# ScalarE scheduling: explicit activation-table preloads, the gate exponential moved behind the Gelu loop, and the second half of the next pair's q evacuation moved from VectorE to ScalarE

A Trainium2 kernel in raw Bass, reviewed for correctness before it was run.

## The reference

~~~python
import numpy as np
import jax
import jax.numpy as jnp
def _softmax(x, axis=-1):
    return jax.nn.softmax(x, axis=axis)
def _gelu(x):
    return jax.nn.gelu(x, approximate=True)
def _silu(x):
    return jax.nn.silu(x)
def _sigmoid(x):
    return jax.nn.sigmoid(x)
def _layernorm(x, axis=-1, eps=1e-05):
    m = jnp.mean(x, axis=axis, keepdims=True)
    v = jnp.var(x, axis=axis, keepdims=True)
    return (x - m) / jnp.sqrt(v + eps)
def _scatter_add(tgt, idx, src, axis=0):
    return tgt.at[idx].add(src)
def _segment_sum(src, seg, n):
    return jax.ops.segment_sum(src, seg, n)
kernel_name = 'mk_prb_d1_jaxref_r8_f9694c'
def setup_inputs(seed: int=0):
    np.random.seed(seed)
    _w = jnp.asarray
    def _L0_attn_setup():
        import jax, jax.numpy as jnp
        import numpy as np
        B, S, DIM, H, DH = (1, 1024, 256, 32, 64)
        W = 128
        CBS = 64
        NMEM = 4
        SCALE = DH ** (-0.5)
        def rms_norm(x, w):
            eps = jnp.finfo(x.dtype).eps
            return x * jax.lax.rsqrt(jnp.mean(x * x, axis=-1, keepdims=True) + eps) * w
        def local_attention(q, k, v):
            b, h, n, d = q.shape
            nb = n // W
            qb = q.reshape(b, h, nb, W, d)
            kb = k.reshape(b, h, nb, W, d)
            vb = v.reshape(b, h, nb, W, d)
            prev = lambda t: jnp.concatenate([jnp.zeros_like(t[:, :, :1]), t[:, :, :-1]], axis=2)
            kk = jnp.concatenate([prev(kb), kb], axis=3)
            vv = jnp.concatenate([prev(vb), vb], axis=3)
            sim = jnp.einsum('bhnid,bhnjd->bhnij', qb, kk) * SCALE
            qi = jnp.arange(nb)[:, None] * W + jnp.arange(W)[None, :]
            kj = (jnp.arange(nb)[:, None] - 1) * W + jnp.arange(2 * W)[None, :]
            dist = qi[:, :, None] - kj[:, None, :]
            allowed = (dist >= 0) & (dist <= W) & (kj[:, None, :] >= 0)
            sim = jnp.where(allowed[None, None], sim, -jnp.finfo(sim.dtype).max)
            attn = jax.nn.softmax(sim, axis=-1)
            out = jnp.einsum('bhnij,bhnjd->bhnid', attn, vv)
            return out.reshape(b, h, n, d)
        key = jax.random.key(seed)
        ks = jax.random.split(key, 12)
        di = H * DH
        f = lambda k, shape: jax.random.normal(k, shape, jnp.float32) * 0.02
        return dict(inp=jax.random.normal(ks[0], (B, S, DIM), jnp.float32), rms_w=jnp.ones((DIM,), jnp.float32), w_qkv=f(ks[1], (DIM, 3 * di)), k_pos=f(ks[2], (H, CBS, DH)), v_pos=f(ks[3], (H, CBS, DH)), kc_w=f(ks[4], (H, DH, DH, CBS)), kc_b=f(ks[5], (H, DH)), vc_w=f(ks[6], (H, DH, DH, CBS)), vc_b=f(ks[7], (H, DH)), mem_kv=f(ks[8], (2, H, NMEM, DH)), w_comb=f(ks[9], (DIM, 3 * H)), b_comb=jnp.zeros((3 * H,), jnp.float32), w_out=f(ks[10], (di, DIM)))
    _L0_attn_in = _L0_attn_setup()
    def _L0_ffn_setup():
        import jax, jax.numpy as jnp
        import numpy as np
        EPS = 1e-08
        def _bit_quant(w):
            scale = jnp.maximum(jnp.mean(jnp.abs(w)), EPS)
            w_ternary = jnp.clip(jnp.round(w / scale), -1.0, 1.0)
            return w + jax.lax.stop_gradient(w_ternary - w)
        key = jax.random.key(seed)
        k = jax.random.split(key, 5)
        emb, dff = (256, 1024)
        B, S = (4, 256)
        x = jax.random.normal(k[0], (B, S, emb), dtype=jnp.float32)
        w1 = jax.random.normal(k[1], (dff, emb), dtype=jnp.float32) * 0.02
        b1 = jax.random.normal(k[2], (dff,), dtype=jnp.float32) * 0.02
        w2 = jax.random.normal(k[3], (emb, dff), dtype=jnp.float32) * 0.02
        b2 = jax.random.normal(k[4], (emb,), dtype=jnp.float32) * 0.02
        return {'x': x, 'w1': w1, 'b1': b1, 'w2': w2, 'b2': b2}
    _L0_ffn_in = _L0_ffn_setup()
    _d = {'L0_attn_inp': _L0_attn_in['inp'], 'L0_attn_rms_w': _L0_attn_in['rms_w'], 'L0_attn_w_qkv': _L0_attn_in['w_qkv'], 'L0_attn_k_pos': _L0_attn_in['k_pos'], 'L0_attn_v_pos': _L0_attn_in['v_pos'], 'L0_attn_kc_w': _L0_attn_in['kc_w'], 'L0_attn_kc_b': _L0_attn_in['kc_b'], 'L0_attn_vc_w': _L0_attn_in['vc_w'], 'L0_attn_vc_b': _L0_attn_in['vc_b'], 'L0_attn_mem_kv': _L0_attn_in['mem_kv'], 'L0_attn_w_comb': _L0_attn_in['w_comb'], 'L0_attn_b_comb': _L0_attn_in['b_comb'], 'L0_attn_w_out': _L0_attn_in['w_out'], 'L0_ffn_w1': _L0_ffn_in['w1'], 'L0_ffn_b1': _L0_ffn_in['b1'], 'L0_ffn_w2': _L0_ffn_in['w2'], 'L0_ffn_b2': _L0_ffn_in['b2']}
    _x0 = _d['L0_attn_inp']
    _d['L0_attn_inp'] = jax.random.normal(jax.random.fold_in(jax.random.key(seed), 1), (1, 1024, 256), dtype=_x0.dtype)
    del _x0
    return _d
def reference(L0_attn_inp, L0_attn_rms_w, L0_attn_w_qkv, L0_attn_k_pos, L0_attn_v_pos, L0_attn_kc_w, L0_attn_kc_b, L0_attn_vc_w, L0_attn_vc_b, L0_attn_mem_kv, L0_attn_w_comb, L0_attn_b_comb, L0_attn_w_out, L0_ffn_w1, L0_ffn_b1, L0_ffn_w2, L0_ffn_b2):
    def _L0_attn_ref(inp, rms_w, w_qkv, k_pos, v_pos, kc_w, kc_b, vc_w, vc_b, mem_kv, w_comb, b_comb, w_out):
        import jax, jax.numpy as jnp
        import numpy as np
        B, S, DIM, H, DH = (1, 1024, 256, 32, 64)
        W = 128
        CBS = 64
        NMEM = 4
        SCALE = DH ** (-0.5)
        def rms_norm(x, w):
            eps = jnp.finfo(x.dtype).eps
            return x * jax.lax.rsqrt(jnp.mean(x * x, axis=-1, keepdims=True) + eps) * w
        def local_attention(q, k, v):
            b, h, n, d = q.shape
            nb = n // W
            qb = q.reshape(b, h, nb, W, d)
            kb = k.reshape(b, h, nb, W, d)
            vb = v.reshape(b, h, nb, W, d)
            prev = lambda t: jnp.concatenate([jnp.zeros_like(t[:, :, :1]), t[:, :, :-1]], axis=2)
            kk = jnp.concatenate([prev(kb), kb], axis=3)
            vv = jnp.concatenate([prev(vb), vb], axis=3)
            sim = jnp.einsum('bhnid,bhnjd->bhnij', qb, kk) * SCALE
            qi = jnp.arange(nb)[:, None] * W + jnp.arange(W)[None, :]
            kj = (jnp.arange(nb)[:, None] - 1) * W + jnp.arange(2 * W)[None, :]
            dist = qi[:, :, None] - kj[:, None, :]
            allowed = (dist >= 0) & (dist <= W) & (kj[:, None, :] >= 0)
            sim = jnp.where(allowed[None, None], sim, -jnp.finfo(sim.dtype).max)
            attn = jax.nn.softmax(sim, axis=-1)
            out = jnp.einsum('bhnij,bhnjd->bhnid', attn, vv)
            return out.reshape(b, h, n, d)
        b, n, _ = inp.shape
        x = rms_norm(inp, rms_w)
        q, k, v = jnp.split(x @ w_qkv, 3, axis=-1)
        split = lambda t: t.reshape(b, n, H, DH).transpose(0, 2, 1, 3)
        q, k, v = (split(q), split(k), split(v))
        nc = n // CBS
        kb = (k + jnp.tile(k_pos, (1, nc, 1))).reshape(b, H, nc, CBS, DH)
        vb = (v + jnp.tile(v_pos, (1, nc, 1))).reshape(b, H, nc, CBS, DH)
        ck = jnp.einsum('bhnti,hoit->bhno', kb, kc_w) + kc_b[None, :, None, :]
        cv = jnp.einsum('bhnti,hoit->bhno', vb, vc_w) + vc_b[None, :, None, :]
        ck = jnp.concatenate([jnp.broadcast_to(mem_kv[0], (b, H, NMEM, DH)), ck], axis=2)
        cv = jnp.concatenate([jnp.broadcast_to(mem_kv[1], (b, H, NMEM, DH)), cv], axis=2)
        csim = jnp.einsum('bhid,bhjd->bhij', q, ck) * SCALE
        cq_seq = jnp.arange(n)
        ck_seq = (jnp.arange(nc) + 1) * CBS - 1
        ck_seq = jnp.concatenate([jnp.full((NMEM,), -1, ck_seq.dtype), ck_seq])
        cmask = ck_seq[None, :] < cq_seq[:, None]
        csim = jnp.where(cmask[None, None], -jnp.finfo(csim.dtype).max, csim)
        cattn = jax.nn.softmax(csim, axis=-1)
        comp = jnp.einsum('bhij,bhjd->bhid', cattn, cv)
        local = local_attention(q, k, v)
        cw = jax.nn.sigmoid(x @ w_comb + b_comb).reshape(b, n, H, 3).transpose(0, 2, 1, 3)
        out = (cw[..., 0:1] + cw[..., 1:2]) * local + cw[..., 2:3] * comp
        out = out.transpose(0, 2, 1, 3).reshape(b, n, H * DH)
        return out @ w_out
    def _L0_ffn_ref(x, w1, b1, w2, b2):
        import jax, jax.numpy as jnp
        import numpy as np
        EPS = 1e-08
        def _bit_quant(w):
            scale = jnp.maximum(jnp.mean(jnp.abs(w)), EPS)
            w_ternary = jnp.clip(jnp.round(w / scale), -1.0, 1.0)
            return w + jax.lax.stop_gradient(w_ternary - w)
        w1q = _bit_quant(w1)
        w2q = _bit_quant(w2)
        h = jnp.einsum('bsd,fd->bsf', x, w1q) + b1
        h = jax.nn.gelu(h, approximate=False)
        return jnp.einsum('bsf,df->bsd', h, w2q) + b2
    x = L0_attn_inp
    xn = _layernorm(x, axis=-1)
    x = x + _L0_attn_ref(xn, L0_attn_rms_w, L0_attn_w_qkv, L0_attn_k_pos, L0_attn_v_pos, L0_attn_kc_w, L0_attn_kc_b, L0_attn_vc_w, L0_attn_vc_b, L0_attn_mem_kv, L0_attn_w_comb, L0_attn_b_comb, L0_attn_w_out) + _L0_ffn_ref(xn, L0_ffn_w1, L0_ffn_b1, L0_ffn_w2, L0_ffn_b2)
    return x
_drawn_inputs = setup_inputs
def setup_inputs(seed=0):
    import zlib
    import numpy as np
    out = dict(_drawn_inputs(seed))
    spreads = {'L0_attn_rms_w': (1.0, 0.6), 'L0_attn_b_comb': (0.0, 0.8)}
    factors = {'L0_attn_w_qkv': 8.0,
     'L0_attn_k_pos': 200.0,
     'L0_attn_v_pos': 8.0,
     'L0_attn_kc_w': 8.0,
     'L0_attn_kc_b': 200.0,
     'L0_attn_vc_w': 8.0,
     'L0_attn_vc_b': 200.0,
     'L0_attn_w_comb': 8.0,
     'L0_attn_w_out': 8.0,
     'L0_ffn_b1': 50.427,
     'L0_ffn_b2': 200.0}
    for name, (base, spread) in spreads.items():
        noise = np.random.default_rng([zlib.crc32(name.encode()), seed]).standard_normal(out[name].shape)
        drawn = base * np.exp(spread * noise) if base else spread * noise
        out[name] = jnp.asarray(drawn.astype(out[name].dtype))
    for name, factor in factors.items():
        out[name] = (out[name] * factor).astype(out[name].dtype)
    return out
~~~

## The kernel before

This version passed the check below.

Parts that the change does not touch are left out, as marked.

~~~python
from contextlib import ExitStack
import concourse.bass as bass
from concourse import mybir
F32 = mybir.dt.float32
F32R = mybir.dt.float32r
ALU = mybir.AluOpType
ACT = mybir.ActivationFunctionType
AX = mybir.AxisListType
P = 128
S, DIM, H, DH = 1024, 256, 32, 64
W = 128
CBS = 64
NB = S // CBS
T = S // P
KT = DIM // P
NP = H // 2
DFF = 1024
FT = DFF // P
SCALE = DH ** -0.5
NEG = -1e30
LN_EPS, RMS_EPS, Q_EPS = 1e-5, 1.1920929e-07, 1e-8
ROUND = 1.5 * 2 ** 23
PRO_ITEMS = ([f"{n}{j}" for n in ("xr", "pos") for j in range(4)] + ["k0", "k1", "v0", "v1"]
             + [f"xn{j}" for j in range(4)] + ["q0", "q1", "t0", "t1", "g0", "g1"]
             + [f"{n}{j}" for n in ("w1", "w2") for j in range(4)])
FFN_ITEMS = [f"h{g}_{f}" for g in range(2) for f in range(FT)]
FFN_OUT = [f"f{g}_{j}" for g in range(2) for j in range(2)]
ORDER = PRO_ITEMS + [x for g in range(2) for x in FFN_ITEMS[g * FT:(g + 1) * FT] + FFN_OUT[g * 2:g * 2 + 2]]
RING0 = len(ORDER)
PAIR_ITEMS = ["k0", "k1", "v0", "v1", "q0", "q1", "c0", "c1", "t0", "t1"]
RING_PER_PAIR = len(PAIR_ITEMS)
assert RING0 % 2 == 0 and all(int(x[-1]) % 2 == n % 2 for n, x in enumerate(ORDER))
def layer(nc, inp, rms_w, w_qkv, k_pos, v_pos, kc_w, kc_b, vc_w, vc_b, w_comb, b_comb, w_out,
          w1, b1, w2, b2, out):
    with ExitStack() as ctx:
        def sb(name, shape, dtype=F32, at=ctx):
            return at.enter_context(nc.sbuf_tensor(name, shape, dtype))
        def sem(name):
            return ctx.enter_context(nc.semaphore(name))
# ... lines 40 to 59 left out
        kz.append([kqv1[:, 0], kqv1[:, 1]])
        q_T = [sb("q_T0", [P, S]), kqv1[:, 2]]
        v_T = sb("v_T", [P, S])
        v_tok = [sb("v_tok0", [P, T, P]), kqv1[:, 3].rearrange("p (t n) -> p t n", t=T)]
# ... lines 64 to 71 left out
        prob = sb("prob", [P, 4, 2, 2 * W])
        turned_o = sb("turned_o", [P, 2, 2, 4 * P])
        prob_T = turned_o[:, 0].rearrange("p a (c n) -> p a c n", c=4)
        o_T = turned_o[:, 1]
        ncol = sb("ncol", [P, T, 2])
        lsum = sb("lsum", [P, T, 2])
        rinv = sb("rinv", [P, T, 2])
        rloc = sb("rloc", [P, T, 2])
        gate_p = sb("gate_p", [P, 2, T, 2])
        gate = sb("gate", [P, NP, 2, T, 2])
        c_s = sb("c_s", [P, T, 2, NB])
        c_e = sb("c_e", [P, T, 2, NB])
        c_f = sb("c_f", [P, T, 2 * NB])
        c_p = sb("c_p", [P, T, 3, 2 * NB], F32R)
        c_m = sb("c_m", [P, T * 2])
        c_l = sb("c_l", [P, T * 2])
        c_r = sb("c_r", [P, T * 2])
        c_g = sb("c_g", [P, T * 2])
        pc_T = sb("pc_T", [P, S], F32R)
        conv_s = sb("conv_s", [P, P])
        ck_bd = sb("ck_bd", [P, 2 * NB])
        cv_f = sb("cv_f", [P, P])
        cv_bd = sb("cv_bd", [P, P], F32R)
        ident = sb("ident", [P, P])
        sel = sb("sel", [P, 64])
        sel_v = sb("sel_v", [P, 3, 32])
        ones = sb("ones", [P, P])
        mask_l = sb("mask_l", [P, 2, W])
        mask_c = sb("mask_c", [P, T, NB])
        block_m = sb("block_m", [P, 2, DH])
        rms_c = sb("rms_c", [P, KT])
        b1_c = sb("b1_c", [P, FT])
        b2_r = sb("b2_r", [P, DIM])
        bc_r = sb("bc_r", [P, 3 * H])
        wcomb = sb("wcomb", [P, KT, 3 * H])
        stat = sb("stat", [P, 8, T])
        wstat = sb("wstat", [P, 12])
        sig = sb("sig", [P, T, 3 * H])
        xr = xc = xr_xn
        w1_s = raw[:, 0:2048].rearrange("p (j c) -> p j c", j=FT)
        w2_s = raw[:, 2048:4096].rearrange("p (j f) -> p j f", j=2)
        pos_raw = raw[:, 4096:6144].rearrange("p (h d) -> p h d", h=H)
        w_abs = s_neg[:].rearrange("p a b c -> p (a b c)")
        g_f = s_neg[:].rearrange("p a b c -> p (a b c)").rearrange("p (a n) -> p a n", a=2)
        bn = sb("bn", [P, T, 6])
        mv = sb("mv", [P, T, 2])
        bank = [ctx.enter_context(nc.psum_tensor(f"bank{n}", [P, 512], F32)) for n in range(8)]
        ring, p_conv, p_sim, p_pt, p_o, p_y = bank[0:2], bank[2], bank[3:5], bank[5], bank[6], bank[7]
        ck_ps = p_conv[:, 128:160]
        cv_ps = p_conv[0:96, 192:256]
        csim_ps = p_conv[:, 256:512].rearrange("p (b h n) -> p b h n", b=T, h=2)
        x_in = [sem(f"x_in{g}") for g in range(4)]
        rms_in, small_in, w12_in, pos_in = sem("rms_in"), sem("small_in"), sem("w12_in"), sem("pos_in")
        proj_in = [sem(f"proj_in{s}") for s in range(2)]
        conv_in = [sem(f"conv_in{s}") for s in range(2)]
        bias_in = [sem(f"bias_in{s}") for s in range(2)]
        outw_in = [sem(f"outw_in{s}") for s in range(2)]
        consts = sem("consts")
        xr_ready, xn_ready = sem("xr_ready"), sem("xn_ready")
        rt_in, rt_out = sem("rt_in"), sem("rt_out")
        dch = sem("dch")
        pch = sem("pch")
        wabs, wsum, wtot, wq_ready = sem("wabs"), sem("wsum"), sem("wtot"), sem("wq_ready")
        wscale, w2q_ready, b2_added = sem("wscale"), sem("w2q_ready"), sem("b2_added")
        glog, gexp, gates = sem("glog"), sem("gexp"), sem("gates")
        filled = [sem(f"ring_filled{n}") for n in range(2)]
        emptied = [sem(f"ring_emptied{n}") for n in range(2)]
        bd2_ready, bd_ready, conv_done, conv_evac = sem("bd2_ready"), sem("bd_ready"), sem("conv_done"), sem("conv_evac")
        sel_done, ckcv, csim_done = sem("sel_done"), sem("ckcv"), sem("csim_done")
        csim_read, cs_ready, ce_ready, pc_ready = sem("csim_read"), sem("cs_ready"), sem("ce_ready"), sem("pc_ready")
        w_split = sem("w_split")
        xr_T_ready, x_split = sem("xr_T_ready"), sem("x_split")
        xn_h_ready, gh_ready, g_split = sem("xn_h_ready"), sem("gh_ready"), sem("g_split")
        cchain, lchain = sem("cchain"), sem("lchain")
        sim_done, sim_read, exp_done = sem("sim_done"), sem("sim_read"), sem("exp_done")
# ... lines 147 to 150 left out
        FREE_SIM, FREE_EXP, FREE_PT, FREE_PV, FREE_Y, FREE_BANK = 2, 4, 4, 2, 3, 1
        def wait_filled(eng, k):
            eng.wait_ge(filled[k % 2], k // 2 + 1)
        def pro(name):
            return ORDER.index(name)
        class Pair:
            def __init__(self, i, s):
                self.i, self.s, self.p = i, s, i * 2 + s
                self.nxt = None if s == -1 else (1 - s)
                self.nxt_use = i + s
            def ordinal_last(self, name):
                return self.p * (RING_PER_PAIR // 2) + (RING0 // 2 + 1)
            def ordinal(self, name):
                return self.p * (RING_PER_PAIR // 2) + (RING0 // 2 + PAIR_ITEMS.index(name) // 2 + 1)
        def ring_wait_free(pe, b, ordinal):
            pe.wait_ge(emptied[b], ordinal - 1)
        block = ctx.enter_context(nc.Block())
        @block.sync
        def _(sp):
# ... lines 170 to 193 left out
            sp.dma_start(b1_c[:], b1.rearrange("(f p) -> p f", p=P), allow_slow_non_contiguous=True).then_inc(small_in, 16)
            sp.dma_start(b2_r[:], b2.partition_broadcast(P)).then_inc(small_in, 16)
            sp.dma_start(bc_r[:], b_comb.partition_broadcast(P)).then_inc(small_in, 16)
            sp.dma_start(wcomb[:], w_comb.rearrange("(k p) n -> p k n", p=P)).then_inc(small_in, 16)
            load_conv(0, 0)
            sp.wait_ge(consts, 1)
            load_bias(0, 0)
            load_outw(0, 0)
            load_proj(1, 1)
            load_bias(1, 1)
            load_outw(1, 1)
            sp.wait_ge(filled[1], pro("f1_1") // 2 + 1)
            load_conv(1, 1)
            def pair(i, s):
                p = i * 2 + s
                sp.wait_ge(filled[1], p * (RING_PER_PAIR // 2) + (RING0 // 2 - 2))
                load_proj(p + 2, s)
                sp.wait_ge(conv_evac, p + 1)
                load_conv(p + 2, s)
                load_bias(p + 2, s)
                sp.wait_ge(y_done, p * 4 + (FREE_Y + 4))
                load_outw(p + 2, s)
            with sp.Fori(0, NP // 2 - 1) as i:
                pair(i, 0)
                pair(i, 1)
            for m in range(4):
                sp.wait_ge(y_added, 4 * (NP - 1) + m + 1 + FREE_BANK)
                sp.dma_start(out[0, 256 * m:256 * m + 256].rearrange("(b p) c -> p b c", p=P),
                             acc[:, 2 * m:2 * m + 2]).then_inc(stored, 16)
            sp.wait_ge(stored, 64)
        @block.gpsimd
        def _(pool):
            n = [0]
            def link(ins):
                n[0] += 1
                ins.then_inc(pch, 1)
                pool.wait_ge(pch, n[0])
            for s in range(2):
                link(pool.memset(conv_b[s][:], 0.0))
            pool.sem_inc(consts, 1)
            link(pool.memset(ident[:], 0.0))
            link(pool.affine_select(out=ident[:], in_=ident[:], compare_op=ALU.not_equal, fill=1.0, base=0,
                                    pattern=[[-1, P]], channel_multiplier=1))
            pool.sem_inc(consts, 1)
            link(pool.memset(ones[:], 1.0))
            def split_weights(slot, use, q):
                split_high(slot, use, 0)
                split_high(slot, use, 1)
                split_low(slot, q, 0)
                split_low(slot, q, 1)
            def split_high(slot, use, kt):
                if kt == 0:
                    pool.wait_ge(proj_in[slot], (use + 1) * 32)
                    pool.sem_inc(split_begun, 1)
                pool.tensor_copy(out=pw_h[:, kt], in_=proj_w[slot][:, kt]).then_inc(w_split, 1)
            def split_low(slot, q, kt):
                pool.wait_ge(w_split, q * 4 + (kt + 2))
                pool.tensor_tensor(out=pw_l[:, kt], in0=proj_w[slot][:, kt], in1=pw_h[:, kt], op=ALU.subtract).then_inc(w_split, 1)
                if kt == KT - 1:
                    pool.wait_ge(w_split, q * 4 + 4)
            split_weights(0, 0, 0)
            link(pool.memset(kz[0][0][64:128], 0.0))
            link(pool.memset(kz[0][1][0:64], 0.0))
            link(pool.memset(kvb[:], 0.0))
            pool.sem_inc(consts, 1)
            link(pool.memset(mask_l[:], 0.0))
            link(pool.memset(mask_c[:], 0.0))
            link(pool.memset(block_m[:], 1.0))
            link(pool.tensor_tensor(out=sel[:], in0=ident[:, 0:64], in1=ident[:, 64:128], op=ALU.add))
            link(pool.tensor_copy(out=sel_v[:], in_=sel[:, 32:64].unsqueeze(1).broadcast_to([P, 3, 32])))
            link(pool.affine_select(out=mask_l[:, 0], in_=mask_l[:, 0], compare_op=ALU.is_ge, fill=NEG, base=0,
                                    pattern=[[1, W]], channel_multiplier=-1))
            link(pool.affine_select(out=mask_l[:, 1], in_=mask_l[:, 1], compare_op=ALU.is_ge, fill=NEG, base=0,
                                    pattern=[[-1, W]], channel_multiplier=1))
            link(pool.affine_select(out=mask_c[:], in_=mask_c[:], compare_op=ALU.is_ge, fill=NEG, base=CBS - 1,
# ... lines 269 to 276 left out
            link(pool.tensor_copy(out=cv_bd[:], in_=cv_f[:]))
            pool.tensor_copy(out=pc_T[:].rearrange("p (b n) -> p b n", b=T), in_=cv_f[:].unsqueeze(1).broadcast_to([P, T, P])).then_inc(consts, 1)
            pool.sem_inc(sim_read, FREE_SIM)
            pool.sem_inc(exp_done, FREE_EXP)
# ... lines 281 to 307 left out
            build(0, 0, 1)
            pool.wait_ge(filled[1], pro("q1") // 2 + 1)
            split_weights(1, 0, 1)
            for b in range(2):
                pool.wait_ge(filled[b], pro(f"h1_{FT - 2 + b}") // 2 + 1)
            link(pool.memset(kz[1][0][64:128], 0.0))
            link(pool.memset(kz[1][1][0:64], 0.0))
            pool.sem_inc(consts, 1)
            def pair(i, s, prep, split):
                pr = Pair(i, s)
                def scale(b):
                    lo = 0 if b else W
                    pool.wait_ge(r_ready, pr.p * T + (b + 1))
                    pool.tensor_tensor(out=prob[:, b % 4, :, lo:], in0=prob[:, b % 4, :, lo:],
                                       in1=rloc[:, b].unsqueeze(2).broadcast_to([P, 2, 2 * W - lo]), op=ALU.mult).then_inc(p_ready, 1)
                scale(0)
                if prep:
                    pool.wait_ge(conv_done, pr.p + 1)
                    pool.wait_ge(emptied[0], pr.ordinal("k0"))
                    build(pr.p + 1, pr.nxt, 0)
                    pool.wait_ge(emptied[0], pr.ordinal("v0"))
                    build(pr.p + 1, pr.nxt, 1)
                for b in range(1, T):
                    scale(b)
                    if split and b == 2:
                        pool.wait_ge(filled[1], pr.ordinal("q1"))
                    if split and b in (2, 3):
                        split_high(s, i + 1, b - 2)
                    if split and b in (4, 5):
                        split_low(s, pr.p + 2, b - 4)
            with pool.Fori(0, NP // 2 - 1) as i:
                pair(i, 0, True, True)
# ... lines 340 to 343 left out
        def _(pe):
            cnt = [0]
            def item_pro(name, fn):
                k = pro(name)
                if k >= 2:
                    pe.wait_ge(emptied[k % 2], k // 2)
                fn(ring[k % 2]).then_inc(filled[k % 2], 1)
            def tr4(blocks, idn=None):
                def f(ps):
# ... lines 353 to 367 left out
            def conv(slot, t0, t1):
# ... lines 369 to 373 left out
                return last
            pe.wait_ge(consts, 2)
            for kt in range(KT):
                for half in range(2):
# ... lines 378 to 440 left out
            conv(0, 0, CBS).then_inc(conv_done, 1)
            def pair(i, s, prep):
                pr = Pair(i, s)
                p, nx = pr.p, pr.nxt
                def item(name, fn):
                    b = int(name[1])
                    ring_wait_free(pe, b, pr.ordinal(name) if prep else pr.ordinal_last(name))
                    fn(ring[b]).then_inc(filled[b], 1)
                def sim(b):
                    if b == 1:
# ... lines 451 to 453 left out
                    for h in range(2):
                        last = pe.matmul(p_sim[b % 2][:, h * 256 + (0 if b else W):(h + 1) * 256], q_T[s][:, b * P:(b + 1) * P],
                                         kz[s][h][:, lo:(b + 1) * W], start=True, stop=True)
                    last.then_inc(sim_done, 1)
# ... lines 458 to 473 left out
                def comp_out(half):
                    pe.wait_ge(emptied[half], pr.ordinal(f"c{half}") if prep else pr.ordinal_last(f"c{half}"))
                    pe.wait_ge(o_evac, p * 2 + (half + FREE_BANK))
                    pe.matmul(p_o[:], cv_bd[:], pc_T[:, half * 512:half * 512 + 512], start=True, stop=False,
# ... lines 478 to 499 left out
                sim(0)
                if prep:
                    pe.wait_ge(w_split, p * 4 + 8)
                    item("k0", project(1, 0))
                    item("k1", project(1, 1))
                pe.wait_ge(ckcv, p + 1)
                for b in range(T):
                    last = pe.matmul(csim_ps[:, b].rearrange("p h n -> p (h n)"), q_T[s][:, b * P:(b + 1) * P], ck_bd[:],
                                     start=True, stop=True, skip_group_check=True)
                last.then_inc(csim_done, 1)
                if prep:
                    item("v0", project(2, 0))
                    item("v1", project(2, 1))
                sim(1)
                if prep:
                    item("q0", project(0, 0))
                    item("q1", project(0, 1))
                turn_probs(0)
                sim(2)
# ... lines 519 to 527 left out
                for b in range(T):
                    if b:
                        turn_probs(b)
                        if b + 2 < T:
                            sim(b + 2)
                    if prep:
                        if b == 0:
                            for half in range(2):
                                pe.wait_ge(emptied[half], pr.ordinal(f"v{half}"))
                                item(f"t{half}", v_back(half))
                        else:
                            if b == 1:
                                pe.wait_ge(bd_ready, p * 4 + 8)
                                pe.wait_ge(bd2_ready, p * 4 + 8)
                                pe.wait_ge(conv_in[nx], (pr.nxt_use + 1) * 64)
                                pe.wait_ge(csim_read, p + 1)
                            conv(nx, 8 * (b - 1), 8 * b)
                    if b == 4:
                        comp_out(1)
                    pv(b)
                    if b in (5, 6):
                        y(b - 5)
                if prep:
                    conv(nx, 56, CBS).then_inc(conv_done, 1)
                y(2)
                y(3)
            pe.wait_ge(consts, 5)
            with pe.Fori(0, NP // 2 - 1) as i:
                pair(i, 0, True)
                pair(i, 1, True)
            pair(NP // 2 - 1, 0, True)
            pair(NP // 2 - 1, 1, False)
        @block.scalar
        def _(act):
            def item_pro(name):
                k = pro(name)
                assert k % 2 == 0
                act.wait_ge(filled[0], k // 2 + 1)
                return ring[0]
            def take(name, slot, ps, ins_wait=None):
                if name == "k0":
                    act.copy(kz[slot][0][0:64, 0:512], ps[0:64, :])
                    return act.copy(kz[slot][1][64:128, 0:512], ps[64:128, :])
                if name == "v0":
                    return act.copy(v_T[:, 0:512], ps[:])
                if name == "q0":
                    return act.mul(q_T[slot][:, 0:512], ps[:], SCALE)
                if name == "t0":
                    return act.copy(v_tok[slot][:, 0:4].rearrange("p b n -> p (b n)"), ps[:])
                return act.copy(pc_T[0:96, 0:512], ps[0:96, :])
            for r in range(2):
                act.wait_ge(rt_in, r + 1)
                act.activation(stat[:, 4 + r], stat[:, 2 + r], ACT.Sqrt).then_inc(rt_out, 1)
            act.wait_ge(rms_in, 16)
            for kt in range(KT):
                ps = item_pro(f"xr{2 * kt}")
                act.activation(xr_T[:, kt, 0:512], ps[:], ACT.Copy, scale=rms_c[:, kt:kt + 1]).then_inc(xr_T_ready, 1)
                act.activation(xr_h[:, kt, 0:512], ps[:], ACT.Copy, scale=rms_c[:, kt:kt + 1]).then_inc(emptied[0], 1)
            for m in range(4):
                wait_filled(act, pro(f"pos{m}"))
                act.copy(pos_T[:, 4 * m:4 * m + 4].rearrange("p a b c -> p (a b c)"), ring[m % 2][:]).then_inc(emptied[m % 2], 1)
            def abs_sums(n, w_s):
                act.wait_ge(w12_in, 32)
                for half in range(2):
                    part = w_s[:, 4 * half:4 * half + 4] if n == 0 else w_s[:, half:half + 1]
                    if n + half:
                        act.wait_ge(wabs, 2 * n + half)
                    act.activation(w_abs.rearrange("p (a b) -> p a b", a=part.shape[1]), part, ACT.Abs,
                                   accum_out=wstat[:, 4 + 2 * n + half:5 + 2 * n + half]).then_inc(wabs, 1)
            act.wait_ge(consts, 3)
            abs_sums(0, w1_s)
            take("k0", 0, item_pro("k0")).then_inc(emptied[0], 1)
            abs_sums(1, w2_s)
            take("v0", 0, item_pro("v0")).then_inc(emptied[0], 1)
            for kt in range(KT):
                for half in range(2):
                    wait_filled(act, pro(f"xn{2 * kt + half}"))
                    act.copy(xn_h[:, kt, 512 * half:512 * half + 512], ring[half][:]).then_inc(xn_h_ready, 1)
            for name in ("q0", "t0"):
                take(name, 0, item_pro(name)).then_inc(emptied[0], 1)
            ps = item_pro("g0")
            act.copy(sig[:, 0:4].rearrange("p b n -> p (b n)"), ps[:, 0:384]).then_inc(emptied[0], 1)
            for kt in range(KT):
                act.activation(w1_T[:, kt, 0:512], item_pro(f"w1{2 * kt}")[:], ACT.Copy, bias=-ROUND).then_inc(emptied[0], 1)
            for m in (0, 2):
                act.activation(w2_T[:, 2 * m:2 * m + 2].rearrange("p f e -> p (f e)"), item_pro(f"w2{m}")[:],
                               ACT.Copy, bias=-ROUND).then_inc(emptied[0], 1)
            act.wait_ge(glog, 1)
            act.activation(sig[:], sig[:], ACT.Exp, scale=-1.0).then_inc(gexp, 1)
            act.wait_ge(small_in, 64)
            for g in range(2):
                for ft in range(FT):
                    k = pro(f"h{g}_{ft}")
                    n = FT * g + ft
                    wait_filled(act, k)
                    if n >= 2:
                        act.wait_ge(g_split, n - 1)
                    if ft % 2 == 0:
                        act.activation(g_h[:, ft], ring[k % 2][:], ACT.Gelu, bias=b1_c[:, ft:ft + 1]).then_inc(gh_ready, 1)
                    act.activation(g_f[:, ft % 2], ring[k % 2][:], ACT.Gelu, bias=b1_c[:, ft:ft + 1]).then_inc(emptied[k % 2], 1)
            def pair(i, s, prep):
                pr = Pair(i, s)
                p = pr.p
                def evac(name):
                    act.wait_ge(filled[0], pr.ordinal(name) if prep else pr.ordinal_last(name))
                    take(name, s if name == "c0" else pr.nxt, ring[0]).then_inc(emptied[0], 1)
                def exps(b):
                    lo = 0 if b else W
                    act.wait_ge(sim_read, p * T + (b + 1 + FREE_SIM))
                    act.wait_ge(pt_done, p * T + (b + 1))
                    for h in range(2):
                        act.activation(prob[:, b % 4, h, lo:], s_neg[:, b % 2, h, lo:], ACT.Exp, bias=ncol[:, b, h:h + 1],
                                       scale=-1.0, accum_out=lsum[:, b, h:h + 1]).then_inc(exp_done, 1)
                exps(0)
                if prep:
                    evac("k0")
                act.wait_ge(cs_ready, p + 1)
                act.activation(c_e[:], c_s[:], ACT.Exp).then_inc(ce_ready, 1)
                if prep:
                    evac("v0")
                exps(1)
                if prep:
                    evac("q0")
                evac("c0")
                for b in range(T):
                    act.wait_ge(pt_done, p * T + (b + 1 + FREE_PT))
                    act.wait_ge(pv_done, p * T + (b - 1 + FREE_PV))
                    turned = p_pt[:].rearrange("p (a n) -> p a n", a=4)
                    which = slice(0, 4) if b else slice(1, 4, 2)
                    act.copy(prob_T[:, b % 2, which], turned[:, which]).then_inc(pt_evac, 1)
                    if b + 2 < T:
                        exps(b + 2)
                    if b == 0 and prep:
                        evac("t0")
            act.wait_ge(consts, 5)
            with act.Fori(0, NP // 2 - 1) as i:
                pair(i, 0, True)
                pair(i, 1, True)
            pair(NP // 2 - 1, 0, True)
            pair(NP // 2 - 1, 1, False)
        @block.vector
        def _(dve):
            n = [0]
            def link(ins):
                n[0] += 1
                ins.then_inc(dch, 1)
                dve.wait_ge(dch, n[0])
            def item_pro(name):
                k = pro(name)
                dve.wait_ge(filled[k % 2], k // 2 + 1)
                return ring[k % 2]
            def over(a):
                return a.unsqueeze(2).broadcast_to([P, T, DIM])
            for b in range(T):
                if b % 2 == 0:
                    dve.wait_ge(x_in[b // 2], 16)
                last = dve.bn_stats(out=bn[:, b], in_=acc[:, b])
            link(last)
            for b in range(T):
                last = dve.bn_aggr(out=mv[:, b], in_=bn[:, b])
            link(last)
            var = mv[:, :, 1]
            dve.tensor_scalar(stat[:, 2], var, LN_EPS, None, ALU.add).then_inc(rt_in, 1)
            dve.wait_ge(rt_out, 1)
            link(dve.reciprocal(stat[:, 6], stat[:, 4]))
            link(dve.tensor_tensor(out=stat[:, 0], in0=stat[:, 6], in1=stat[:, 6], op=ALU.mult))
            link(dve.tensor_tensor(out=stat[:, 1], in0=stat[:, 0], in1=var, op=ALU.mult))
            dve.tensor_scalar(stat[:, 3], stat[:, 1], RMS_EPS, None, ALU.add).then_inc(rt_in, 1)
            dve.wait_ge(rt_out, 2)
            link(dve.reciprocal(stat[:, 7], stat[:, 5]))
            link(dve.tensor_tensor(out=stat[:, 0], in0=stat[:, 7], in1=stat[:, 6], op=ALU.mult))
            for b in range(T):
                dve.tensor_scalar(xr[:, b], acc[:, b], mv[:, b, 0:1], stat[:, 0, b:b + 1], ALU.subtract, ALU.mult).then_inc(xr_ready, 1)
            def evac_pro(name, dst, kt=None):
# ... lines 702 to 706 left out
            def take(name, slot, ps):
# ... lines 708 to 710 left out
                if name == "v1":
                    return dve.tensor_copy(v_T[:, 512:1024], ps[:])
                if name == "q1":
                    return dve.tensor_scalar(q_T[slot][:, 512:1024], ps[:], SCALE, None, ALU.mult)
                if name == "t1":
                    return dve.tensor_copy(v_tok[slot][:, 4:8].rearrange("p b n -> p (b n)"), ps[:])
# ... lines 717 to 736 left out
            for b in range(T):
                dve.tensor_scalar(xc[:, b], acc[:, b], mv[:, b, 0:1], stat[:, 6, b:b + 1], ALU.subtract, ALU.mult).then_inc(xn_ready, 1)
            dve.wait_ge(consts, 3)
            for half in range(2):
                dve.wait_ge(emptied[half], pro(f"pos{2 + half}") // 2 + 1)
# ... lines 742 to 758 left out
            for kt in range(KT):
                for half in range(2):
# ... lines 761 to 763 left out
                    dve.tensor_tensor(out=xn_l[:, kt, c], in0=ps[:], in1=xn_h[:, kt, c], op=ALU.subtract).then_inc(emptied[half], 1)
            prep0("q1")
            prep0("t1")
            dve.wait_ge(small_in, 64)
            ps = item_pro("g1")
            dve.tensor_copy(sig[:, 4:8].rearrange("p b n -> p (b n)"), ps[:, 0:384]).then_inc(emptied[1], 1)
            for b in range(2):
                dve.wait_ge(emptied[b], pro(f"g{b}") // 2 + 1)
            dve.tensor_tensor(out=sig[:], in0=sig[:], in1=bc_r[:].unsqueeze(1).broadcast_to([P, T, 3 * H]), op=ALU.add).then_inc(glog, 1)
            for kt in range(KT):
                ps = item_pro(f"w1{2 * kt + 1}")
# ... lines 775 to 792 left out
            def conv_out(q, slot, use):
                dve.wait_ge(conv_done, q + 1)
                dve.wait_ge(bias_in[slot], (use + 1) * 64)
                dve.tensor_tensor(out=conv_s[:], in0=p_conv[:, 0:128], in1=conv_b[slot][:], op=ALU.add).then_inc(conv_evac, 1)
            dve.wait_ge(gexp, 1)
            link(dve.tensor_scalar(sig[:], sig[:], 1.0, None, ALU.add))
            link(dve.reciprocal(sig[:], sig[:]))
            sg = sig[:].rearrange("p b (q h k) -> p q b h k", h=2, k=3)
            dve.tensor_tensor(out=gate[:, :, 0], in0=sg[:, :, :, :, 0], in1=sg[:, :, :, :, 1], op=ALU.add).then_inc(gates, 1)
            dve.tensor_copy(gate[:, :, 1], sg[:, :, :, :, 2]).then_inc(gates, 1)
            conv_out(0, 0, 0)
            dve.wait_ge(gates, 2)
            CCHAIN, LCHAIN = 9, 8
            def pair(i, s, prep):
                pr = Pair(i, s)
                p = pr.p
                c, l = [0], [0]
                def link_c(ins):
                    c[0] += 1
                    ins.then_inc(cchain, 1)
                    dve.wait_ge(cchain, p * CCHAIN + c[0])
                def evac(name):
                    dve.wait_ge(filled[1], pr.ordinal(name) if prep else pr.ordinal_last(name))
                    if name in ("k1", "v1"):
                        build(p + 1, int(name == "v1"), ring[1])
                    take(name, s if name == "c1" else pr.nxt, ring[1]).then_inc(emptied[1], 1)
                def scores(b):
                    c0 = 0 if b else 1
# ... lines 821 to 823 left out
                    for h in range(2):
                        ins = dve.tensor_tensor_reduce(
                            out=s_neg[:, b % 2, h, c0 * W:].rearrange("p (c j) -> p c j", j=W),
                            in0=p_sim[b % 2][:, h * 256 + c0 * W:(h + 1) * 256].rearrange("p (c j) -> p c j", j=W),
                            in1=mask_l[:, c0:], scale=-1.0, scalar=-NEG * 2, op0=ALU.add, op1=ALU.min,
                            accum_out=ncol[:, b, h:h + 1])
                    ins.then_inc(sim_read, 1)
# ... lines 831 to 839 left out
                    a = acc[:, 2 * j:2 * j + 2].rearrange("p b c -> p (b c)")
                    dve.tensor_tensor(out=a, in0=a, in1=(p_y if j < 3 else p_sim[1])[:], op=ALU.add).then_inc(y_added, 1)
                def o_out(half):
                    dve.wait_ge(pv_done, p * T + (4 * half + 4 + FREE_PV))
                    dve.wait_ge(y_done, p * 4 + (2 * half - 2 + FREE_Y))
                    dve.tensor_copy(o_T[:, half], p_o[:]).then_inc(o_evac, 1)
                dve.wait_ge(sel_done, p + 1)
                for h in range(2):
                    dve.tensor_copy(ck_bd[64 * h:64 * h + 64, 16 * h:16 * h + 16], ck_ps[64 * h:64 * h + 64, 16 * h:16 * h + 16])
                link_c(dve.tensor_tensor(out=cv_f[0:96].rearrange("p (h o) -> p h o", h=2), in0=cv_ps.unsqueeze(1).broadcast_to([96, 2, DH]),
                                         in1=block_m[0:96], op=ALU.mult))
                link_c(dve.tensor_copy(cv_bd[0:96], cv_f[0:96]))
                dve.tensor_tensor(out=cv_bd[64:96], in0=cv_f[64:96], in1=cv_bd[64:96], op=ALU.subtract).then_inc(ckcv, 1)
                link_c(dve.tensor_copy(gate_p[:].rearrange("p a b c -> p (a b c)"), gate[:, bass.ds(p, 1)].rearrange("p q a b c -> p (q a b c)")))
                scores(0)
                if prep:
                    evac("k1")
                row_scale(0)
                dve.wait_ge(csim_done, p + 1)
                dve.tensor_tensor(out=c_s[:], in0=csim_ps, in1=mask_c[:].unsqueeze(2).broadcast_to([P, T, 2, NB]), op=ALU.add).then_inc(csim_read, 1)
                dve.wait_ge(csim_read, p + 1)
                cs2 = c_s[:].rearrange("p b h n -> p (b h) n")
                link_c(dve.tensor_reduce(c_m[:], cs2, AX.X, ALU.max))
                dve.tensor_tensor(out=cs2, in0=cs2, in1=c_m[:].unsqueeze(2).broadcast_to([P, 2 * T, NB]), op=ALU.subtract).then_inc(cs_ready, 1)
                if prep:
                    evac("v1")
                scores(1)
                dve.wait_ge(ce_ready, p + 1)
                ce2 = c_e[:].rearrange("p b h n -> p (b h) n")
                link_c(dve.tensor_reduce(c_l[:], ce2, AX.X, ALU.add))
                link_c(dve.reciprocal(c_r[:], c_l[:]))
                link_c(dve.tensor_tensor(out=c_g[:], in0=c_r[:], in1=gate_p[:, 1].rearrange("p b h -> p (b h)"), op=ALU.mult))
                link_c(dve.tensor_tensor(out=c_f[:].rearrange("p b (h n) -> p (b h) n", h=2), in0=ce2,
                                         in1=c_g[:].unsqueeze(2).broadcast_to([P, 2 * T, NB]), op=ALU.mult))
                link_c(dve.tensor_copy(c_p[:, :, 0:3:2], c_f[:].unsqueeze(2).broadcast_to([P, T, 2, 2 * NB])))
                dve.tensor_tensor(out=c_p[:, :, 1], in0=c_f[:], in1=c_p[:, :, 0], op=ALU.subtract).then_inc(pc_ready, 1)
                row_scale(1)
                if prep:
                    evac("q1")
                evac("c1")
                for b in range(T):
                    if b == 4:
                        o_out(0)
                    if b + 2 < T:
                        scores(b + 2)
                        row_scale(b + 2)
                    if b == 0 and prep:
                        evac("t1")
                    if b in (6, 7):
                        y_add(b - 6)
                o_out(1)
                if prep:
                    conv_out(p + 1, pr.nxt, pr.nxt_use)
                y_add(2)
                y_add(3)
                assert c[0] == CCHAIN and l[0] == LCHAIN, (c, l)
            dve.wait_ge(consts, 5)
            with dve.Fori(0, NP // 2 - 1) as i:
                pair(i, 0, True)
                pair(i, 1, True)
            pair(NP // 2 - 1, 0, True)
            pair(NP // 2 - 1, 1, False)
_INS = ["L0_attn_inp", "L0_attn_rms_w", "L0_attn_w_qkv", "L0_attn_k_pos", "L0_attn_v_pos", "L0_attn_kc_w",
        "L0_attn_kc_b", "L0_attn_vc_w", "L0_attn_vc_b", "L0_attn_w_comb", "L0_attn_b_comb", "L0_attn_w_out",
        "L0_ffn_w1", "L0_ffn_b1", "L0_ffn_w2", "L0_ffn_b2"]
def kernel(**inputs):
    import numpy as _np
    import concourse.bacc as _bacc
    from concourse import mybir as _mybir
    from concourse.bass_utils import run_bass_kernel_spmd as _run
    nc = _bacc.Bacc("TRN2", target_bir_lowering=False, num_devices=1)
    arrays, args = {}, []
    for name in _INS:
        a = _np.ascontiguousarray(inputs[name])
        arrays[f"in_{name}_dram"] = a
        args.append(nc.dram_tensor(f"in_{name}_dram", a.shape, _mybir.dt.from_np(a.dtype), kind="ExternalInput").ap())
    args.append(nc.dram_tensor("out_0_dram", (1, S, DIM), F32, kind="ExternalOutput").ap())
# ... lines 917 to 920 left out
~~~

## The change

The change removes activation-table switches from ScalarE's critical path and lightens VectorE inside the head-pair loop. A one-column scratch tile `unused`, cleared by GpSimd, lets ScalarE run a dummy activation that brings in the Gelu table before the FFN and the Exp table at the top of each loop trip. The gate `Exp` moves behind the Gelu loop, so that it shares a table with the softmax work that follows. ScalarE also takes over the scaled copy of `q1`, and evacuates `q0` before `exps(1)` so that the projection ring frees earlier.

~~~diff
--- before.py
+++ after.py
@@ -105,8 +105,9 @@
         bc_r = sb("bc_r", [P, 3 * H])
         wcomb = sb("wcomb", [P, KT, 3 * H])
         stat = sb("stat", [P, 8, T])
         wstat = sb("wstat", [P, 12])
+        unused = sb("unused", [P, 1])
         sig = sb("sig", [P, T, 3 * H])
         xr = xc = xr_xn
         w1_s = raw[:, 0:2048].rearrange("p (j c) -> p j c", j=FT)
         w2_s = raw[:, 2048:4096].rearrange("p (j f) -> p j f", j=2)
@@ -227,8 +228,9 @@
             def link(ins):
                 n[0] += 1
                 ins.then_inc(pch, 1)
                 pool.wait_ge(pch, n[0])
+            link(pool.memset(unused[:], 0.0))
             for s in range(2):
                 link(pool.memset(conv_b[s][:], 0.0))
             pool.sem_inc(consts, 1)
             link(pool.memset(ident[:], 0.0))
@@ -574,8 +576,11 @@
                     return act.mul(q_T[slot][:, 0:512], ps[:], SCALE)
                 if name == "t0":
                     return act.copy(v_tok[slot][:, 0:4].rearrange("p b n -> p (b n)"), ps[:])
                 return act.copy(pc_T[0:96, 0:512], ps[0:96, :])
+            def load_table(func):
+                act.activation(unused[:], unused[:], func)
+            act.wait_ge(consts, 1)
             for r in range(2):
                 act.wait_ge(rt_in, r + 1)
                 act.activation(stat[:, 4 + r], stat[:, 2 + r], ACT.Sqrt).then_inc(rt_out, 1)
             act.wait_ge(rms_in, 16)
@@ -606,15 +611,14 @@
             for name in ("q0", "t0"):
                 take(name, 0, item_pro(name)).then_inc(emptied[0], 1)
             ps = item_pro("g0")
             act.copy(sig[:, 0:4].rearrange("p b n -> p (b n)"), ps[:, 0:384]).then_inc(emptied[0], 1)
+            load_table(ACT.Gelu)
             for kt in range(KT):
                 act.activation(w1_T[:, kt, 0:512], item_pro(f"w1{2 * kt}")[:], ACT.Copy, bias=-ROUND).then_inc(emptied[0], 1)
             for m in (0, 2):
                 act.activation(w2_T[:, 2 * m:2 * m + 2].rearrange("p f e -> p (f e)"), item_pro(f"w2{m}")[:],
                                ACT.Copy, bias=-ROUND).then_inc(emptied[0], 1)
-            act.wait_ge(glog, 1)
-            act.activation(sig[:], sig[:], ACT.Exp, scale=-1.0).then_inc(gexp, 1)
             act.wait_ge(small_in, 64)
             for g in range(2):
                 for ft in range(FT):
                     k = pro(f"h{g}_{ft}")
@@ -624,8 +628,10 @@
                         act.wait_ge(g_split, n - 1)
                     if ft % 2 == 0:
                         act.activation(g_h[:, ft], ring[k % 2][:], ACT.Gelu, bias=b1_c[:, ft:ft + 1]).then_inc(gh_ready, 1)
                     act.activation(g_f[:, ft % 2], ring[k % 2][:], ACT.Gelu, bias=b1_c[:, ft:ft + 1]).then_inc(emptied[k % 2], 1)
+            act.wait_ge(glog, 1)
+            act.activation(sig[:], sig[:], ACT.Exp, scale=-1.0).then_inc(gexp, 1)
             def pair(i, s, prep):
                 pr = Pair(i, s)
                 p = pr.p
                 def evac(name):
@@ -644,11 +650,14 @@
                 act.wait_ge(cs_ready, p + 1)
                 act.activation(c_e[:], c_s[:], ACT.Exp).then_inc(ce_ready, 1)
                 if prep:
                     evac("v0")
+                if prep:
+                    evac("q0")
                 exps(1)
                 if prep:
-                    evac("q0")
+                    act.wait_ge(filled[1], pr.ordinal("q1"))
+                    act.mul(q_T[pr.nxt][:, 512:1024], ring[1][:], SCALE).then_inc(emptied[1], 1)
                 evac("c0")
                 for b in range(T):
                     act.wait_ge(pt_done, p * T + (b + 1 + FREE_PT))
                     act.wait_ge(pv_done, p * T + (b - 1 + FREE_PV))
@@ -660,8 +669,9 @@
                     if b == 0 and prep:
                         evac("t0")
             act.wait_ge(consts, 5)
             with act.Fori(0, NP // 2 - 1) as i:
+                load_table(ACT.Exp)
                 pair(i, 0, True)
                 pair(i, 1, True)
             pair(NP // 2 - 1, 0, True)
             pair(NP // 2 - 1, 1, False)
@@ -873,10 +883,8 @@
                                          in1=c_g[:].unsqueeze(2).broadcast_to([P, 2 * T, NB]), op=ALU.mult))
                 link_c(dve.tensor_copy(c_p[:, :, 0:3:2], c_f[:].unsqueeze(2).broadcast_to([P, T, 2, 2 * NB])))
                 dve.tensor_tensor(out=c_p[:, :, 1], in0=c_f[:], in1=c_p[:, :, 0], op=ALU.subtract).then_inc(pc_ready, 1)
                 row_scale(1)
-                if prep:
-                    evac("q1")
                 evac("c1")
                 for b in range(T):
                     if b == 4:
                         o_out(0)
~~~

## The check

The check is the build for the chip, then a run in the instruction-level simulator with its race detector on. The run must end, and the outputs must be finite and agree with the reference within bounds. The ways it can end:

A. it passes
B. a data race: two accesses to the same memory (SBUF, PSUM or DRAM) that nothing orders, a PSUM bank conflict among them
C. a semaphore race: a wait that different increments can meet, or an increment or clear that is not ordered with a wait and can change what the wait sees
D. deadlock or hang: instructions wait on each other for ever, whether the build finds the cycle, the simulator stops, or the run times out
E. NaN or inf turns up in an output or on the way
F. wrong values: finite, but they differ from the reference by more than the check allows
G. a read of memory that was never written or still holds another tile's data, or an access out of bounds
H. the build refuses the kernel: no space, an operand or instruction that the hardware rules do not allow, or a check of the builder such as low-precision accumulation
I. the chip stops the program with an error

## The review, before the run

**The new tile `unused`.** GpSimd writes it first: `link(pool.memset(unused[:], 0.0))` waits for its own completion, and `consts` is incremented only later. ScalarE passes `act.wait_ge(consts, 1)` before any use, so there is no uninitialised read. The extra `link` only shifts a running count, so the visible `pch` waits still match.

The dummy activations carry no increment. The next ScalarE instruction that has one covers them, as the old code already assumes for the first copy of `take("k0")`. Between two `load_table` calls ScalarE waits on PE or VectorE work that depends on such an increment. The read-after-write is therefore ordered.

**Values in `unused`: the least trusted place.** `act.activation(unused[:], unused[:], func)` works in place, and nothing resets the tile. `load_table(ACT.Gelu)` leaves gelu(0) = 0. `load_table(ACT.Exp)` stands inside `act.Fori(0, NP // 2 - 1)`, and NP = 16 gives seven trips:

- trip 0: exp(0) = 1
- trip 1: 2.718
- trip 2: 15.15
- trip 3: about 3.8e6
- trip 4: exp(3.8e6), which overflows fp32 to +inf
- trips 5 and 6: exp(inf) = inf

The tile never feeds an output, so the layer's numbers are untouched. An instruction still writes inf on trip 4 and reads it on trip 5. A simulator that watches for non-finite values stops there. The Trainium skill's ScalarE activation page gives no protection: +Inf input to exp yields +Inf.

**Gate exponential.** `glog` is raised by VectorE before the FFN evacuations. `gexp` is awaited only at `dve.wait_ge(gexp, 1)`, after the omitted block, and no FFN work appears beyond that wait. ScalarE's Gelu loop needs `g_split`, whose producer appears to lie before the `gexp` wait, so no cycle is visible. Nothing else touches `sig` in between.

**`q1` on ScalarE, ring semaphores.** Per pair, `emptied[1]` still receives five increments: k1, v1, c1 and t1 from VectorE, and q1 from ScalarE. PE fills `q1` only after v1's increment. ScalarE waits `filled[1]` at `pr.ordinal("q1")`, which is 5p + RING0/2 + 3. PE fills `c1` only after q1's increment, and VectorE's c1 increment follows that fill. The increments from the two engines are totally ordered. The prologue already mixes engines on this semaphore.

**`q1`, data.** `ring[1]` is read between its fill and `emptied[1]`. The old readers of `q_T[pr.nxt][:, 512:1024]` are the previous pair's `sim` and `csim` matmuls, which precede the q1 fill on PE. Its next readers follow PE's wait for c1, which includes q1. Scale and column range match VectorE's old `tensor_scalar`. The removed `evac("q1")` used no `link_c`, so `CCHAIN` stays 9.

**ScalarE order within a pair.** `q0` now precedes `exps(1)`. PE reaches q0 after `sim(1)`, and needs v0 emptied by ScalarE but not `exps(1)`. PE reaches q1 once VectorE has emptied v1, which comes before VectorE's `row_scale(1)`. `row_scale(1)` then gets `exps(1)`. c0 needs `turn_probs(0)`, which rests on `exps(0)`, already issued. No cycle. The peeled last pair skips both moved steps through `prep`.

**Build.** The four-byte tile `unused` is the only space cost. The functions used are all present in the old code, and the operands are [128, 1] fp32.

**Numerics of the outputs.** Unchanged apart from which engine multiplies q1 by 0.125, an exact scale.

Every ordering suspicion is closed. What remains is the iterated exponential. It harms only a scratch tile, so a pass is possible if non-finite intermediates are tolerated.

Chances: A 13%, B 3%, C 2%, D 3%, E 74%, F 2%, G 1%, H 2%, I 0%.

Forecast: E

## The result

The version produced NaN or inf.

~~~text
NonfiniteError: dt.float32@unused_set:[[1, 128], [1, 1]]_acted has 128 nonfinite elements, 100%
~~~

## The repair

A later version passed the same check. Against the failing version:

~~~diff
--- before.py
+++ after.py
@@ -100,19 +100,19 @@
         mask_c = sb("mask_c", [P, T, NB])
         block_m = sb("block_m", [P, 2, DH])
         rms_c = sb("rms_c", [P, KT])
         b1_c = sb("b1_c", [P, FT])
         b2_r = sb("b2_r", [P, DIM])
         bc_r = sb("bc_r", [P, 3 * H])
         wcomb = sb("wcomb", [P, KT, 3 * H])
         stat = sb("stat", [P, 8, T])
         wstat = sb("wstat", [P, 12])
-        unused = sb("unused", [P, 1])
+        unused = sb("unused", [P, 2])
         sig = sb("sig", [P, T, 3 * H])
         xr = xc = xr_xn
         w1_s = raw[:, 0:2048].rearrange("p (j c) -> p j c", j=FT)
         w2_s = raw[:, 2048:4096].rearrange("p (j f) -> p j f", j=2)
         pos_raw = raw[:, 4096:6144].rearrange("p (h d) -> p h d", h=H)
         w_abs = s_neg[:].rearrange("p a b c -> p (a b c)")
         g_f = s_neg[:].rearrange("p a b c -> p (a b c)").rearrange("p (a n) -> p a n", a=2)
         bn = sb("bn", [P, T, 6])
         mv = sb("mv", [P, T, 2])
@@ -572,19 +572,19 @@
                     return act.copy(kz[slot][1][64:128, 0:512], ps[64:128, :])
                 if name == "v0":
                     return act.copy(v_T[:, 0:512], ps[:])
                 if name == "q0":
                     return act.mul(q_T[slot][:, 0:512], ps[:], SCALE)
                 if name == "t0":
                     return act.copy(v_tok[slot][:, 0:4].rearrange("p b n -> p (b n)"), ps[:])
                 return act.copy(pc_T[0:96, 0:512], ps[0:96, :])
             def load_table(func):
-                act.activation(unused[:], unused[:], func)
+                act.activation(unused[:, 0:1], unused[:, 1:2], func)
             act.wait_ge(consts, 1)
             for r in range(2):
                 act.wait_ge(rt_in, r + 1)
                 act.activation(stat[:, 4 + r], stat[:, 2 + r], ACT.Sqrt).then_inc(rt_out, 1)
             act.wait_ge(rms_in, 16)
             for kt in range(KT):
                 ps = item_pro(f"xr{2 * kt}")
                 act.activation(xr_T[:, kt, 0:512], ps[:], ACT.Copy, scale=rms_c[:, kt:kt + 1]).then_inc(xr_T_ready, 1)
                 act.activation(xr_h[:, kt, 0:512], ps[:], ACT.Copy, scale=rms_c[:, kt:kt + 1]).then_inc(emptied[0], 1)
~~~

## Which parts matter

Each of these was run through the same check:

- only the part of the repair at lines 109 to 109 (from `unused = sb("unused", [P, 1])`) of the failing version: produced NaN or inf, as before
- only the part of the repair at lines 581 to 581 (from `act.activation(unused[:], unused[:], func)`) of the failing version: was refused by the build ("IndexError: slice (Some(1), Some(2), None) for dimension 1 is out of range [0, 1] for [128, 1] /   line 925, in kernel: layer(nc, *args) /   line 562, in layer: @block.scalar")

## Why

**The fault.** The helper reads and writes the same single column:

`act.activation(unused[:], unused[:], func)`

Each call replaces the input of the next one. The only reset is `link(pool.memset(unused[:], 0.0))` on GpSimd, which runs once before the loop. The call `load_table(ACT.Exp)` stands inside `with act.Fori(0, NP // 2 - 1) as i:`, so from the second trip on the exponential is applied to its own result.

**The arithmetic.** H = 32 gives NP = 16, so the loop has seven trips, 0 to 6. The peeled calls `pair(NP // 2 - 1, ...)` take index 7. The tile starts at 0, and `load_table(ACT.Gelu)` leaves gelu(0) = 0. The loop then writes:

- trip 0: exp(0) = 1
- trip 1: exp(1) = 2.718
- trip 2: exp(2.718) = 15.15
- trip 3: exp(15.15), about 3.8e6
- trip 4: exp(3.8e6), far past the argument of about 88.7 where fp32 overflows

By this count the first non-finite value appears on trip 4. All 128 partitions hold the same number, so all overflow together. That fits the message: the tile is `unused`, the shape is 128 partitions by one element, and "128 nonfinite elements, 100%" are reported. The `_acted` in the name fits the result of an activation. The message does not give a trip number, so trip 4 rests on the arithmetic.

An uninitialised read of this tile would be another fault to consider, outcome G in the check's list. It does not explain this run. GpSimd's memset is linked before its first `pool.sem_inc(consts, 1)`, ScalarE waits with `act.wait_ge(consts, 1)`, and the repair changes neither line.

**The repair.** The tile becomes two columns wide, and the helper becomes:

`act.activation(unused[:, 0:1], unused[:, 1:2], func)`

The memset of `unused[:]` now clears both columns. After that no instruction writes column 1, so every call sees 0. Column 0 is only ever written, with gelu(0) = 0 or exp(0) = 1. The feedback is gone. This cures the fault, because no non-finite value is produced any more.

**What the part runs show.** Widening the tile alone gave NaN or inf as before, since `unused[:]` as both operands still feeds back, now over two columns. The new activation line alone was refused by the build, because column 1 does not exist in a `[128, 1]` tile. The separation of input from output is therefore what removes the fault. The wider allocation only makes room for it, and both lines are needed in this form.

**What has nothing to do with it.** The moved gate `Exp`, the `q1` copy on ScalarE and the earlier `q0` evacuation are not in the repair's diff, and the version that keeps them passed. The `consts` wait and the `memset` were sound.

**What is not settled.** No run shows whether clearing the tile on each trip, or moving the Exp preload in front of the loop, would also pass. Each would stop the growth by the same arithmetic; not run.

## On a chip

By the code, no harm to the result: `unused` is read only by the dummy activations, so an inf there cannot reach `out`; the one objection shown is the checker's. The Trainium skill's page "ScalarE: Activation LUTs" lists +Inf to +Inf for exp as an ordinary special result and mentions no error. Nothing shown runs this version on a chip.

## The review in hindsight

The review was right in letter and cause. The deciding step was to treat the preload as a loop-carried computation: it noted that the helper "works in place, and nothing resets the tile", took the trip count from `NP // 2 - 1`, and wrote out the value per trip up to "trip 4: exp(3.8e6), which overflows fp32 to +inf".

It also separated two questions that are easy to merge. It argued that the layer's numbers stay correct, and still held that a simulator watching for non-finite values would stop. The run bears out the second half: the error names `unused` and no output tensor. The failing run shows no output comparison; the pass of the repaired version, which keeps the other edits, supports the first half.

The ordering arguments for `q1`, `glog` and the ring were not the cause, and the repaired version passed with all of those edits still in place. No real flaw.

## What to carry to other kernels

When a change adds an instruction whose result nobody uses, such as a table preload, trace its operand through every trip of the loop as if the value mattered. An in-place activation on a scratch tile, repeated without a reset, is a recurrence, and an iterated exp from 0 leaves the fp32 range on the fifth application. Give such an instruction a constant input that it never writes, at which the function is finite, and a separate output. Here that needed both a wider tile and a changed operand, and neither passed alone.
